# Splitting the score and value matmuls into 64-row halves and placing the second value half after the next batch's scores

A Trainium2 kernel in Tile, reviewed for correctness before it was run.

## The reference

~~~python
import numpy as np
import jax
import jax.numpy as jnp
def _softmax(x, axis=-1):
    return jax.nn.softmax(x, axis=axis)
def _gelu(x):
    return jax.nn.gelu(x, approximate=True)
def _silu(x):
    return jax.nn.silu(x)
def _sigmoid(x):
    return jax.nn.sigmoid(x)
def _layernorm(x, axis=-1, eps=1e-05):
    m = jnp.mean(x, axis=axis, keepdims=True)
    v = jnp.var(x, axis=axis, keepdims=True)
    return (x - m) / jnp.sqrt(v + eps)
def _scatter_add(tgt, idx, src, axis=0):
    return tgt.at[idx].add(src)
def _segment_sum(src, seg, n):
    return jax.ops.segment_sum(src, seg, n)
kernel_name = 'mk_cond_resid_d1_seqx_r2_bb4d94'
def setup_inputs(seed: int=0):
    np.random.seed(seed)
    _w = jnp.asarray
    def _rec_inputs():
        import jax
        import jax.numpy as jnp
        _rk = jax.random.key(seed)
        x = -0.0002928 + 1 * jax.random.normal(jax.random.fold_in(_rk, 1), (64, 128, 512), jnp.float32)
        _lenS = 128 - jax.random.randint(jax.random.fold_in(_rk, 7), (64,), 0, max(1, 128 // 4) + 1, jnp.int32)
        _lenS2 = 128 - jax.random.randint(jax.random.fold_in(_rk, 8), (64,), 0, max(1, 128 // 4) + 1, jnp.int32)
        fside_16xSxS_0 = -5.72187e-05 + 0.999849 * jax.random.normal(jax.random.fold_in(_rk, 11), (16, 128, 128), jnp.float32)
        cond_64 = -0.0265395 + 0.99382 * jax.random.normal(jax.random.fold_in(_rk, 13), (64, 64), jnp.float32)
        _validS = jnp.arange(128)[None, :] < _lenS[:, None]
        _validS2 = jnp.arange(128)[None, :] < _lenS2[:, None]
        _causal = jnp.tril(jnp.ones((128, 128), dtype=bool))
        mask_BxS_bk0 = jnp.logical_not(jnp.broadcast_to(_validS[:, :], (64, 128)))
        return (x, fside_16xSxS_0, cond_64, mask_BxS_bk0)
    x, fside_16xSxS_0, cond_64, mask_BxS_bk0 = _rec_inputs()
    def _L0_cond_setup():
        import jax, jax.numpy as jnp
        import numpy as np
        B, N, DIM, H, DH = (2, 1024, 512, 16, 64)
        INNER = H * DH
        EPS = 1e-05
        def layernorm(x, g):
            mean = jnp.mean(x, axis=-1, keepdims=True)
            var = jnp.var(x, axis=-1, keepdims=True)
            return (x - mean) * jax.lax.rsqrt(var + EPS) * g
        key = jax.random.key(seed)
        ks = jax.random.split(key, 10)
        x = jax.random.normal(ks[0], (B, N, DIM), dtype=jnp.float32)
        attn_bias = jax.random.normal(ks[1], (H, N, N), dtype=jnp.float32)
        mask = jax.random.randint(ks[2], (B, N), 0, 2).astype(bool)
        g_in = jnp.ones((DIM,), dtype=jnp.float32)
        null_attn_bias = jax.random.normal(ks[3], (H,), dtype=jnp.float32)
        null_kv = jax.random.normal(ks[4], (2, DH), dtype=jnp.float32)
        Wq = jax.random.normal(ks[5], (DIM, INNER), dtype=jnp.float32) * 0.02
        Wkv = jax.random.normal(ks[6], (DIM, 2 * DH), dtype=jnp.float32) * 0.02
        Wo = jax.random.normal(ks[7], (INNER, DIM), dtype=jnp.float32) * 0.02
        g_out = jnp.ones((DIM,), dtype=jnp.float32)
        return {'x': x, 'attn_bias': attn_bias, 'mask': mask, 'g_in': g_in, 'null_attn_bias': null_attn_bias, 'null_kv': null_kv, 'Wq': Wq, 'Wkv': Wkv, 'Wo': Wo, 'g_out': g_out}
    _L0_cond_all = _L0_cond_setup()
    _L0_cond_in = {k: v for k, v in _L0_cond_all.items() if k in ('g_in', 'null_attn_bias', 'Wq', 'Wkv', 'Wo', 'g_out')}
    del _L0_cond_all
    return {'x': x, 'fside_16xSxS_0': fside_16xSxS_0, 'cond_64': cond_64, 'mask_BxS_bk0': mask_BxS_bk0, 'L0_cond_g_in': _L0_cond_in['g_in'], 'L0_cond_null_attn_bias': _L0_cond_in['null_attn_bias'], 'L0_cond_Wq': _L0_cond_in['Wq'], 'L0_cond_Wkv': _L0_cond_in['Wkv'], 'L0_cond_Wo': _L0_cond_in['Wo'], 'L0_cond_g_out': _L0_cond_in['g_out']}
def reference(x, fside_16xSxS_0, cond_64, mask_BxS_bk0, L0_cond_g_in, L0_cond_null_attn_bias, L0_cond_Wq, L0_cond_Wkv, L0_cond_Wo, L0_cond_g_out):
    import jax
    import jax.numpy as jnp
    def _L0_cond_ref(x, attn_bias, mask, g_in, null_attn_bias, null_kv, Wq, Wkv, Wo, g_out):
        import jax, jax.numpy as jnp
        import numpy as np
        B, N, DIM, H, DH = (2, 1024, 512, 16, 64)
        INNER = H * DH
        EPS = 1e-05
        def layernorm(x, g):
            mean = jnp.mean(x, axis=-1, keepdims=True)
            var = jnp.var(x, axis=-1, keepdims=True)
            return (x - mean) * jax.lax.rsqrt(var + EPS) * g
        b, n, _ = x.shape
        scale = DH ** (-0.5)
        xn = layernorm(x, g_in)
        q = (xn @ Wq).reshape(b, n, H, DH).transpose(0, 2, 1, 3) * scale
        kv = xn @ Wkv
        k, v = (kv[..., :DH], kv[..., DH:])
        nk = jnp.broadcast_to(null_kv[0], (b, 1, DH))
        nv = jnp.broadcast_to(null_kv[1], (b, 1, DH))
        k = jnp.concatenate([nk, k], axis=1)
        v = jnp.concatenate([nv, v], axis=1)
        sim = jnp.einsum('bhid,bjd->bhij', q, k)
        null_col = jnp.broadcast_to(null_attn_bias[:, None, None], (H, n, 1))
        bias = jnp.concatenate([null_col, attn_bias], axis=-1)
        sim = sim + bias
        neg = -jnp.finfo(sim.dtype).max
        j = n + 1
        causal_mask = jnp.triu(jnp.ones((n, j), dtype=bool), k=j - n + 1)
        sim = jnp.where(causal_mask, neg, sim)
        mask_p = jnp.pad(mask, ((0, 0), (1, 0)), constant_values=True)
        sim = jnp.where(mask_p[:, None, None, :], sim, neg)
        attn = jax.nn.softmax(sim, axis=-1)
        out = jnp.einsum('bhij,bjd->bhid', attn, v)
        out = out.transpose(0, 2, 1, 3).reshape(b, n, INNER)
        out = out @ Wo
        return layernorm(out, g_out)
    x = x + _L0_cond_ref(x, fside_16xSxS_0, mask_BxS_bk0, L0_cond_g_in, L0_cond_null_attn_bias, cond_64, L0_cond_Wq, L0_cond_Wkv, L0_cond_Wo, L0_cond_g_out)
    return x
_drawn_inputs = setup_inputs
def setup_inputs(seed=0):
    import zlib
    import numpy as np
    out = dict(_drawn_inputs(seed))
    spreads = {'L0_cond_g_in': (1.0, 0.2), 'L0_cond_g_out': (1.0, 0.2)}
    factors = {}
    for name, (base, spread) in spreads.items():
        noise = np.random.default_rng([zlib.crc32(name.encode()), seed]).standard_normal(out[name].shape)
        drawn = base * np.exp(spread * noise) if base else spread * noise
        out[name] = jnp.asarray(drawn.astype(out[name].dtype))
    for name, factor in factors.items():
        out[name] = (out[name] * factor).astype(out[name].dtype)
    return out
~~~

## The kernel before

This version passed the check below.

~~~python
from contextlib import ExitStack
import concourse.bass as bass
import concourse.tile as tile
from concourse import mybir
from concourse.masks import make_identity
from concourse._compat import with_exitstack
FP = mybir.dt.float32
U8 = mybir.dt.uint8
AF = mybir.ActivationFunctionType
ALU = mybir.AluOpType
AX = mybir.AxisListType
PSUM = bass.MemoryType.PSUM
@with_exitstack
def kernel_body(
    ctx: ExitStack,
    tc: tile.TileContext,
    x: bass.AP,
    attn_bias: bass.AP,
    cond: bass.AP,
    mask: bass.AP,
    g_in: bass.AP,
    null_bias: bass.AP,
    w_q: bass.AP,
    w_kv: bass.AP,
    w_o: bass.AP,
    g_out: bass.AP,
    out: bass.AP,
):
    nc = tc.nc
    B, N, DIM = x.shape
    H = attn_bias.shape[0]
    DH = w_kv.shape[1] // 2
    P = 128
    KC = DIM // P
    NC = H // 2
    HC = NC // 2
    GB = 4
    NG = B // GB
    TOK = GB * N
    KVN = 2 * DH + H
    Q = 32
    NQ = P // Q
    NF = NC // 2
    R8 = 2 * NF
    NL = DH
    ROW = 1 + NL + N + 1
    LK, UK = slice(1, 1 + NL), slice(1 + NL, 1 + NL + N)
    assert NQ == GB and NQ == KC
    EPS = 1e-5
    NEG = -1.0e38
    XB = 3
    assert N == P and DH == 64 and TOK == 512
    ctx.enter_context(tc.manual_schedule())
    const = ctx.enter_context(tc.tile_pool(name="const", bufs=1))
    ps_s = ctx.enter_context(tc.tile_pool(name="ps_s", bufs=1, space=PSUM))
    ps_q = ctx.enter_context(tc.tile_pool(name="ps_q", bufs=1, space=PSUM))
    ps_y = ctx.enter_context(tc.tile_pool(name="ps_y", bufs=1, space=PSUM))
    ps_w = ctx.enter_context(tc.tile_pool(name="ps_w", bufs=2, space=PSUM))
    xp = ctx.enter_context(tc.tile_pool(name="xp", bufs=XB))
    rp = ctx.enter_context(tc.tile_pool(name="rp", bufs=2))
    xs, res, m8s = {}, {}, {}
    def load_x(m):
        g, t = divmod(m, GB)
        xs[m] = xp.tile([P, DIM], FP, tag="x", name=f"x_{m}")
        if g < 2:
            nc.sync.dma_start(out=xs[m], in_=x[m])
        else:
            nc.sync.dma_start(
                out=xs[m], in_=x[g * GB : (g + 1) * GB, t * Q : (t + 1) * Q, :]
            )
    def load_res(b):
        res[b] = rp.tile([P, DIM], FP, tag="res", name=f"res_{b}")
        nc.sync.dma_start(out=res[b], in_=x[b])
    gp = ctx.enter_context(tc.tile_pool(name="gp", bufs=2))
    def loads_late(n):
        if 1 <= n and not plain(n - 1):
            load_res(n - 1)
        if 0 <= n and plain(n):
            load_res(n)
        for m in (n + 13, n + 14):
            if m < B and (m > 2 * GB + 2) == (m == n + 14):
                load_x(m)
    def load_mask(g):
        m8s[g] = gp.tile([P, TOK], U8, tag="m8", name=f"m8_{g}")
        nc.sync.dma_start(
            out=m8s[g],
            in_=mask[g * GB : (g + 1) * GB].rearrange("b n -> (b n)").partition_broadcast(P),
        )
    wq = const.tile([P, KC, H * DH], FP, name="wq")
    gin = const.tile([P, KC], FP, name="gin")
    gin8 = const.tile([P, KC], FP, name="gin8")
    wkv = const.tile([P, KC, KVN], FP, name="wkv")
    nkb = const.tile([P, DH], FP, name="nkb")
    nvb = const.tile([P, DH], FP, name="nvb")
    nv2 = const.tile([P, 1], FP, name="nv2")
    nbh = const.tile([P, H], FP, name="nbh")
    biasp = const.tile([P, R8, NL + N], FP, name="biasp")
    wo = const.tile([P, NC, DIM], FP, name="wo")
    gob = const.tile([P, DIM], FP, name="gob")
    wq_r = w_q.rearrange("(kc p) f -> p kc f", p=P)
    for m in range(XB):
        load_x(m)
    xs[XB] = rp.tile([P, DIM], FP, tag="res", name=f"x_{XB}")
    nc.sync.dma_start(out=xs[XB], in_=x[XB])
    nc.scalar.dma_start(out=gin, in_=g_in.rearrange("(kc p) -> p kc", p=P))
    for kc in (2, 0):
        nc.scalar.dma_start(out=wq[:, kc, :], in_=wq_r[:, kc, :])
    for kc in (3, 1):
        nc.sync.dma_start(out=wq[:, kc, :], in_=wq_r[:, kc, :])
    nc.sync.dma_start(out=nkb, in_=cond[0].partition_broadcast(P))
    nc.sync.dma_start(
        out=wkv[:, :, 0 : 2 * DH], in_=w_kv.rearrange("(kc p) f -> p kc f", p=P)
    )
    def load_second():
        nc.sync.dma_start(out=nbh, in_=null_bias.partition_broadcast(P))
        nc.sync.dma_start(out=nvb, in_=cond[1].partition_broadcast(P))
        load_mask(0)
        for m in (4, 5, 6):
            load_x(m)
        load_bias(1)
        for r in range(2):
            nc.sync.dma_start(
                out=nv2[r * DH : (r + 1) * DH, :], in_=cond[1].unsqueeze(1)
            )
    def load_bias(u):
        rows = slice(u * DH, (u + 1) * DH)
        bias_r = attn_bias.rearrange("(u f r) i j -> u r i f j", u=2, r=2)[u]
        for r in range(2):
            rf = slice(r * NF, (r + 1) * NF)
            nc.sync.dma_start(out=biasp[rows, rf, 0:NL], in_=bias_r[r, 0:DH, :, 0:NL])
            nc.sync.dma_start(out=biasp[rows, rf, NL:], in_=bias_r[r, DH:N])
    def causal(u):
        rows = slice(0, P if u else DH)
        for keys, base in ((slice(0, NL), -DH * u), (slice(NL, NL + N), DH - DH * u)):
            nc.gpsimd.affine_select(
                biasp[rows, :, keys],
                biasp[rows, :, keys],
                pattern=[[0, R8], [-1, keys.stop - keys.start]],
                compare_op=ALU.is_ge,
                fill=NEG,
                base=base,
                channel_multiplier=1,
            )
    def load_late():
        nc.sync.dma_start(out=wo, in_=w_o.rearrange("(c p) e -> p c e", p=P))
        nc.sync.dma_start(out=gob, in_=g_out.partition_broadcast(P))
    ident = const.tile([P, P], FP, name="ident")
    make_identity(nc, ident)
    nhalf = const.tile([P, 1], FP, name="nhalf")
    nc.gpsimd.memset(nhalf, -0.5)
    nc.gpsimd.memset(biasp[0:DH], 0.0)
    warm = const.tile([P, 1], FP, name="warm")
    nc.scalar.activation(warm, nhalf, AF.Exp)
    aTb = const.tile([P, 6, R8, Q], FP, name="aTb")
    vnb = const.tile([P, DH + H], FP, name="vnb")
    sp = ctx.enter_context(tc.tile_pool(name="sp", bufs=2))
    bp = ctx.enter_context(tc.tile_pool(name="bp", bufs=2))
    hp = ctx.enter_context(tc.tile_pool(name="hp", bufs=2))
    small = ctx.enter_context(tc.tile_pool(name="small", bufs=4))
    dp = ctx.enter_context(tc.tile_pool(name="dp", bufs=2, space=bass.MemoryType.DRAM))
    xT, qT, kT, vs, nv, mneg = {}, {}, {}, {}, {}, {}
    stats = {}
    def norm_stats(m):
        st = small.tile([P, 6], FP, tag="st", name=f"st_{m}")
        nc.vector.bn_stats(st, xs[m])
        mv = small.tile([P, 2], FP, tag="mv", name=f"mv_{m}")
        nc.vector.bn_aggr(mv, st)
        rstd = small.tile([P, 1], FP, tag="rstd", name=f"rstd_{m}")
        nc.vector.tensor_scalar(rstd, mv[:, 1:2], EPS, None, ALU.add)
        nc.gpsimd.tensor_tensor(rstd, rstd, nhalf, ALU.pow)
        stats[m] = mv, rstd
    def norm_apply(m):
        mv, rstd = stats.pop(m)
        xm = xs[m]
        if m < GB:
            nc.vector.tensor_scalar(
                xm, xm, mv[:, 0:1], rstd, ALU.subtract, ALU.mult
            )
        else:
            nmr = small.tile([P, 1], FP, tag="nmr", name=f"nmr_{m}")
            nc.vector.tensor_scalar(nmr, mv[:, 0:1], rstd, -1.0, ALU.mult, ALU.mult)
            nc.scalar.activation(xm, xm, AF.Identity, bias=nmr, scale=rstd)
    def norm_T(m):
        g, t = divmod(m, GB)
        if t == 0:
            xT[g] = gp.tile([P, GB, KC, N], FP, tag="xT", name=f"xT_{g}")
        xh = xs.pop(m)
        pt = ps_w.tile([P, KC, P], FP, tag="w", name=f"pxT_{m}")
        for kc in range(KC):
            nc.tensor.transpose(pt[:, kc, :], xh[:, kc * P : (kc + 1) * P], ident)
        nc.scalar.copy(xT[g][:, t], pt)
    xbs = {}
    def tokens_T(m):
        g, t = divmod(m, GB)
        if t == 0:
            xbs[g] = hp.tile([P, NQ, KC, NQ, Q], FP, tag="xb", name=f"xb_{g}", bufs=1)
        nc.vector.transpose(
            xbs[g][:, :, :, t, :].rearrange("p j c q -> p c j q"),
            xs.pop(m).rearrange("p (c j k) -> p c j k", c=KC, k=Q),
        )
    xds = {}
    def tokens_out(g):
        xds[g] = dp.tile([P, NQ, KC * NQ * Q], FP, tag="xd", name=f"xd_{g}")
        nc.sync.dma_start(
            out=xds[g], in_=xbs.pop(g).rearrange("p j c t q -> p j (c t q)")
        )
    def tokens_in(g):
        xT[g] = gp.tile([P, GB, KC, N], FP, tag="xT", name=f"xT_{g}")
        xd = xds.pop(g).rearrange("(i p) j e -> j p i e", p=Q)
        for j in range(NQ):
            nc.sync.dma_start(
                out=xT[g][j * Q : (j + 1) * Q].rearrange("p i c n -> p i (c n)"),
                in_=xd[j],
            )
    ktok = {}
    def kv_mm(m, pkv=None):
        g, t = divmod(m, GB)
        if pkv is None:
            pkv = ps_w.tile([P, KVN], FP, tag="w", name=f"pkv_{m}")
        for kc in range(KC):
            nc.tensor.matmul(
                pkv,
                xT[g][:, t, kc, :],
                wkv[:, kc, :],
                start=(kc == 0),
                stop=(kc == KC - 1),
            )
        return pkv
    def kv_out(m, pkv):
        g, t = divmod(m, GB)
        k = bp.tile([P, 2, DH], FP, tag="ktok", name=f"ktok_{m}")
        nc.vector.tensor_copy(k, pkv[:, 0:DH].unsqueeze(1).broadcast_to([P, 2, DH]))
        ktok[m] = k
        if t == 0:
            vs[g] = hp.tile([P, GB, DH + H], FP, tag="vs", name=f"vs_{g}", bufs=3)
        nc.vector.tensor_tensor(vs[g][:, t, :], pkv[:, DH:], vnb, ALU.add)
    def nulls_move(g, ts):
        if ts.start == 0:
            nv[g] = hp.tile([P, GB, DH + H], FP, tag="nv", name=f"nv_{g}")
        lo, hi = slice(0, DH), slice(DH, P)
        n1, n0 = slice(DH, DH + R8), slice(DH + R8, DH + H)
        nc.scalar.copy(nv[g][lo, ts, n1], vs[g][lo, ts, n0])
        nc.scalar.copy(nv[g][hi, ts, n0], vs[g][hi, ts, n1])
        nc.sync.dma_start(
            out=nv[g][hi, ts, 0 : DH + R8], in_=vs[g][lo, ts, 0 : DH + R8]
        )
        nc.sync.dma_start(out=nv[g][lo, ts, n0], in_=vs[g][hi, ts, n0])
    def k_T(m, pk=None):
        if pk is None:
            pk = ps_w.tile([P, N], FP, tag="w", name=f"pkT_{m}")
        nc.tensor.transpose(pk, ktok.pop(m).rearrange("p r d -> p (r d)"), ident)
        return pk
    def kT_out(m, pk):
        kT[m] = hp.tile([P, N], FP, tag="kT", name=f"kT_{m}", bufs=6)
        nc.vector.tensor_copy(kT[m], pk)
    HK, HT, HF = KC // 2, TOK // 2, H * DH // 2
    lo_k, hi_k = slice(0, HK), slice(HK, KC)
    lo_t, hi_t = slice(0, HT), slice(HT, TOK)
    wS = const.tile([P, 3, HK, HF], FP, name="wS")
    a11, a12 = wq[:, lo_k, 0:HF], wq[:, hi_k, 0:HF]
    a21, a22 = wq[:, lo_k, HF:], wq[:, hi_k, HF:]
    s1, s2, s4 = (wS[:, i] for i in range(3))
    s3 = a21
    xS, prod, kept = {}, {}, {}
    def q_tile(g):
        qT[g] = gp.tile([P, NF, GB, 2, 2, DH], FP, tag="qT", name=f"qT_{g}")
    def q_part(g, c, lo=0, hi=GB):
        return qT[g][:, c % NF, lo:hi, :, c // NF, :]
    def q_plain(g, c):
        if c == 0:
            q_tile(g)
        pq = ps_q.tile([P, TOK], FP, tag="ac"[c % 2], name=f"pq_{g}_{c}")
        for kc in (2, 0, 3, 1):
            nc.tensor.matmul(
                pq,
                wq[:, kc, c * P : (c + 1) * P],
                xT[g][:, :, kc, :],
                start=(kc == 2),
                stop=(kc == 1),
            )
        nc.scalar.copy(
            q_part(g, c), pq.rearrange("p (t h i) -> p t h i", t=GB, h=2)
        )
    def weight_sums():
        nc.vector.tensor_tensor(s1, a21, a22, ALU.add)
        nc.vector.tensor_tensor(s2, s1, a11, ALU.subtract)
        nc.vector.tensor_tensor(s4, a12, s2, ALU.subtract)
    def weight_sum_3():
        nc.gpsimd.tensor_tensor(s3, a11, a21, ALU.subtract)
    def token_sum(g, k):
        xS[g, k] = gp.tile([P, GB // 2, HK, N], FP, tag=f"xS{k}", name=f"xS{k}_{g}", bufs=1)
        lo, hi = xT[g][:, 0 : GB // 2], xT[g][:, GB // 2 :]
        b11, b12 = lo[:, :, lo_k], hi[:, :, lo_k]
        b21, b22 = lo[:, :, hi_k], hi[:, :, hi_k]
        p, m = {
            1: (b12, b11),
            2: (b22, xS.get((g, 1))),
            3: (b22, b12),
            4: (b21, xS.get((g, 2))),
        }[k]
        nc.gpsimd.tensor_tensor(xS[g, k], p, m, ALU.subtract)
    def product(g, f, k, pool, tag, start=True):
        if start:
            prod[tag] = pool.tile([P, HT], FP, tag=tag, name=f"p{tag}_{g}_{f}_{k}")
        lo, hi = xT[g][:, 0 : GB // 2], xT[g][:, GB // 2 :]
        t1, t2, t3, t4 = (xS.get((g, i)) for i in range(1, 5))
        w, t = {
            1: (a11, lo[:, :, lo_k]),
            2: (a12, lo[:, :, hi_k]),
            3: (s4, hi[:, :, hi_k]),
            4: (a22, t4),
            5: (s1, t1),
            6: (s2, t2),
            7: (s3, t3),
        }[k]
        for kc in range(HK):
            nc.tensor.matmul(
                prod[tag],
                w[:, kc, f * P : (f + 1) * P],
                t[:, :, kc, :],
                start=(start and kc == 0),
                stop=(kc == HK - 1),
                skip_group_check=not start,
            )
    def keep(tag, name):
        kept[name] = bp.tile([P, HT], FP, tag=f"k{name}", name=f"k{name}", bufs=1)
        nc.scalar.copy(kept[name], prod[tag])
    def q_out(g, c, toks, tag, name=None):
        lo = toks.start // N
        o = q_part(g, c, lo, lo + 2)
        p = prod[tag].rearrange("p (t h i) -> p t h i", t=2, h=2)
        if name is None:
            nc.scalar.copy(o, p)
        else:
            k = kept.pop(name).rearrange("p (t h i) -> p t h i", t=2, h=2)
            nc.vector.tensor_tensor(o, p, k, ALU.add)
    S, nmax, rsum = {}, {}, {}
    def mask_neg(g):
        mneg[g] = gp.tile([P, GB, NL + N], FP, tag="mneg", name=f"mneg_{g}", bufs=1)
        m8 = m8s.pop(g).rearrange("p (t j) -> p t j", t=GB)
        for keys, m in ((slice(0, NL), m8[:, :, 0:NL]), (slice(NL, NL + N), m8)):
            nc.vector.tensor_scalar(
                mneg[g][:, :, keys], m, 0.0, NEG, ALU.is_equal, ALU.mult
            )
    def bias_add(b):
        g, t = divmod(b, GB)
        S[b] = sp.tile([P, R8, ROW], FP, tag="s", name=f"s_{b}")
        nc.gpsimd.tensor_tensor(
            S[b][:, :, 1 : ROW - 1],
            biasp,
            mneg[g][:, t].unsqueeze(1).broadcast_to([P, R8, NL + N]),
            ALU.add,
        )
    def null_copy(b):
        g, t = divmod(b, GB)
        nc.gpsimd.tensor_copy(
            S[b][:, :, 0 : ROW : ROW - 1],
            nv[g][:, t, DH:].rearrange("p (k e) -> p e k", k=2),
        )
    KEYS = LK, UK
    WITH_NULL = slice(0, 1 + NL), slice(1 + NL, ROW)
    def scores(b, hf):
        g, t = divmod(b, GB)
        nk = N if hf == 1 else NL
        ps = ps_s.tile([P, 2, NF, N], FP, tag="s", name=f"ps_{b}_{hf}")
        pv = ps.rearrange("p r f j -> p r (f j)")[:, :, 0 : NF * nk].rearrange(
            "p r (f j) -> p r f j", f=NF
        )
        for f in range(NF):
            if hf == 1:
                for r in range(2):
                    rows = slice(r * DH, (r + 1) * DH)
                    nc.tensor.matmul(
                        pv[:, r, f, :],
                        qT[g][rows, f, t, 1].rearrange("p u i -> p (u i)"),
                        kT[b][rows, :],
                        start=True,
                        stop=True,
                    )
            else:
                for r in range(2):
                    rows = slice(r * DH, (r + 1) * DH)
                    for u in range(2):
                        nc.tensor.matmul(
                            pv[u * DH : (u + 1) * DH, r, f, :],
                            qT[g][rows, f, t, 0, u],
                            kT[b][rows, 0:NL],
                            start=True,
                            stop=True,
                        )
        pss[b, hf] = pv
    pss = {}
    def scores_add(b, hf):
        sv = S[b][:, :, KEYS[hf]].rearrange("p (r f) j -> p r f j", r=2)
        nc.vector.tensor_tensor(sv, pss.pop((b, hf)), sv, ALU.add)
    def scores_max(b, hf):
        if hf == 0:
            nmax[b] = small.tile([P, 2, R8], FP, tag="nmax", name=f"nmax_{b}")
        nc.vector.tensor_reduce(
            nmax[b][:, hf], S[b][:, :, WITH_NULL[hf]], AX.X, ALU.max, negate=True
        )
    def exps(b, hf, lo=0, hi=R8):
        if hf == 0 and lo == 0:
            rsum[b] = small.tile([P, 2, R8], FP, tag="rsum", name=f"rsum_{b}")
        for k in range(lo, hi):
            row = S[b][:, k, WITH_NULL[hf]]
            nc.scalar.activation(
                row,
                row,
                AF.Exp,
                bias=nmax[b][:, hf, k : k + 1],
                accum_out=rsum[b][:, hf, k : k + 1],
            )
    def exps_half(b, hf):
        exps(b, hf)
        rinv(b, hf)
        scale(b, hf)
    rinvs = {}
    def rinv(b, hf):
        rinvs[b, hf] = small.tile([P, R8], FP, tag="rinv", name=f"rinv_{b}_{hf}")
        nc.vector.reciprocal(rinvs[b, hf], rsum[b][:, hf])
    def scale(b, hf):
        sv = S[b][:, :, KEYS[hf]]
        nc.gpsimd.tensor_tensor(
            sv,
            sv,
            rinvs.pop((b, hf)).unsqueeze(2).broadcast_to([P, R8, sv.shape[2]]),
            ALU.mult,
        )
    oT, ys = {}, {}
    sbs = {}
    B2 = B - 8
    aTbs = [aTb]
    def second_aTb():
        aTb2 = hp.tile([P, 6, R8, Q], FP, tag="xb", name="aTb2", bufs=1)
        nc.gpsimd.memset(aTb2, 0.0)
        aTbs.append(aTb2)
    def aT_of(b):
        return aTbs[b % 2 if b >= B2 else 0]
    def blocks_T(b):
        sb = hp.tile([P, 6, R8, Q], FP, tag="sb", name=f"sb_{b}", bufs=1)
        nc.vector.transpose(
            sb.rearrange("p j e q -> p e j q"),
            S[b][:, :, 1 : ROW - 1].rearrange("p e (j k) -> p e j k", k=Q),
        )
        sbs[b] = sb
    def blocks_move(b, take=None):
        sb = sbs[b] if take == 0 else sbs.pop(b)
        count = 0
        for u in range(2):
            for i in range(2):
                src = slice((2 * u + i) * Q, (2 * u + i + 1) * Q)
                for j in range(3 + i):
                    count += 1
                    if take is not None and count % 2 != take:
                        continue
                    dst = slice(j * Q, (j + 1) * Q)
                    jL = j - 2 * u
                    jU, iU = 2 + j, 2 + 2 * u + i
                    if 0 <= jL <= i:
                        js, is_ = slice(jL, jU + 1, jU - jL), slice(i, iU + 1, iU - i)
                    else:
                        js, is_ = slice(jU, jU + 1), slice(iU, iU + 1)
                    queue = nc.scalar if take == 1 else nc.sync
                    queue.dma_start(
                        out=aT_of(b)[dst, is_].rearrange("p s e q -> p s (e q)"),
                        in_=sb[src, js].rearrange("p s e q -> p s (e q)"),
                    )
    def attn_T_pe(b):
        for r in range(2):
            rf = slice(r * NF, (r + 1) * NF)
            pt = ps_q.tile([P, NF, N], FP, tag="ac"[r], name=f"paT_{b}_{r}")
            for f in range(NF):
                nc.tensor.transpose(pt[:, f, :], S[b][:, r * NF + f, UK], ident)
            to = aT_of(b)[:, 2:, rf, :].rearrange("p s f q -> p f s q")
            pt = pt.rearrange("p f (s q) -> p f s q", q=Q)
            if r == 0:
                nc.vector.tensor_copy(to, pt)
            else:
                nc.scalar.copy(to, pt)
        pt = ps_q.tile([P, R8, DH], FP, tag="a", name=f"paL_{b}")
        for k in range(R8):
            for u in range(2):
                rows = slice(u * DH, (u + 1) * DH)
                nc.tensor.matmul(
                    pt[rows, k, :],
                    S[b][rows, k, LK],
                    ident[rows, rows],
                    start=True,
                    stop=True,
                )
        nc.vector.tensor_copy(
            aT_of(b)[:, 0:2].rearrange("p s e q -> p e s q"),
            pt.rearrange("p e (s q) -> p e s q", q=Q),
        )
    def values(b):
        g, t = divmod(b, GB)
        oT[b] = bp.tile([P, NC, N], FP, tag="oT", name=f"oT_{b}")
        po = [
            ps_w.tile([P, 2, 2, NF, Q], FP, tag="w", name=f"po_{b}_{u}")
            for u in range(2)
        ]
        lo, hi = slice(0, DH), slice(DH, P)
        parts = [
            (0, 0, lo, vs[g][lo, t, 0:DH], slice(0, 2)),
            (1, 0, hi, nv[g][hi, t, 0:DH], slice(0, 2)),
            (0, 1, slice(0, P), vs[g][:, t, 0:DH], slice(2, 4)),
            (1, 1, slice(0, P), vs[g][:, t, 0:DH], slice(4, 6)),
        ]
        for u, half, rows, vals, slots in parts:
            for r in range(2):
                nc.tensor.matmul(
                    po[u][r * DH : (r + 1) * DH, half],
                    vals,
                    aT_of(b)[rows, slots, r * NF : (r + 1) * NF],
                    start=True,
                    stop=True,
                )
        for u in range(2):
            nc.scalar.activation(
                oT[b][:, u * NF : (u + 1) * NF, :].rearrange(
                    "p f (s q) -> p s f q", q=Q
                ),
                po[u].rearrange("p h i f q -> p (h i) f q"),
                AF.Identity,
                bias=nv2,
            )
    def out_mm(b):
        py = ps_w.tile([P, DIM], FP, tag="w", name=f"py_{b}")
        for c in range(NC):
            nc.tensor.matmul(
                py, oT[b][:, c, :], wo[:, c, :], start=(c == 0), stop=(c == NC - 1)
            )
        ys[b] = py
    HE = DIM // 2
    P_LAST = B - 7
    lo_e, hi_e = slice(0, HE), slice(HE, DIM)
    lo_c, hi_c = slice(0, HC), slice(HC, NC)
    wT = const.tile([P, 4, HC, HE], FP, name="wT")
    e11, e12 = wo[:, lo_c, lo_e], wo[:, lo_c, hi_e]
    e21, e22 = wo[:, hi_c, lo_e], wo[:, hi_c, hi_e]
    yS = {}
    def paired(p):
        return 1 <= p <= P_LAST and p % 2 == 1
    def plain(b):
        return not (paired(b) or paired(b - 1))
    def out_weight_sum(k):
        p, m = ((e12, e11), (e22, wT[:, 0]), (e22, e12), (e21, wT[:, 1]))[k]
        nc.gpsimd.tensor_tensor(wT[:, k], p, m, ALU.subtract)
    def out_sums(p):
        yS[p] = bp.tile([P, HC, N], FP, tag="yS", name=f"yS_{p}", bufs=1)
        h11, h12 = oT[p][:, lo_c], oT[p][:, hi_c]
        h21, h22 = oT[p + 1][:, lo_c], oT[p + 1][:, hi_c]
        nc.gpsimd.tensor_tensor(yS[p], h21, h22, ALU.add)
        nc.gpsimd.tensor_tensor(h21, h11, h21, ALU.subtract)
        nc.gpsimd.tensor_tensor(h11, yS[p], h11, ALU.subtract)
        nc.gpsimd.tensor_tensor(h12, h12, h11, ALU.subtract)
    def out_product(p, k, pool, tag, start=True):
        key = "y" + tag
        if start:
            prod[key] = pool.tile([P, HE], FP, tag=tag, name=f"py{tag}_{p}_{k}")
        a, b = oT[p], oT[p + 1] if p + 1 in oT else None
        h, w = {
            1: lambda: (a[:, lo_c], e11),
            2: lambda: (a[:, hi_c], e21),
            3: lambda: (a[:, hi_c], e22),
            4: lambda: (b[:, hi_c], wT[:, 3]),
            5: lambda: (yS[p], wT[:, 0]),
            6: lambda: (a[:, lo_c], wT[:, 1]),
            7: lambda: (b[:, lo_c], wT[:, 2]),
        }[k]()
        for c in range(HC):
            nc.tensor.matmul(
                prod[key],
                h[:, c, :],
                w[:, c, :],
                start=(start and c == 0),
                stop=(c == HC - 1),
                skip_group_check=not start,
            )
    def out_keep(tag, name, slot):
        kept[name] = bp.tile([P, HE], FP, tag=f"k{slot}", name=f"k{name}", bufs=1)
        if name == "yu2":
            nc.vector.tensor_copy(kept[name], prod["y" + tag])
        else:
            nc.scalar.copy(kept[name], prod["y" + tag])
    def out_part(b, e, tag, name=None):
        if b not in ys:
            ys[b] = hp.tile([P, DIM], FP, tag="y", name=f"y_{b}", bufs=3)
        o = ys[b][:, lo_e if e == 0 else hi_e]
        if name is None:
            nc.scalar.copy(o, prod["y" + tag])
        else:
            nc.vector.tensor_tensor(o, prod["y" + tag], kept.pop(name), ALU.add)
    yn = {}
    def pair_stats(b):
        st = small.tile([P, 6], FP, tag="st", name=f"sto_{b}")
        nc.vector.bn_stats(st, ys[b])
        mv = small.tile([P, 2], FP, tag="mvo", name=f"mvo_{b}")
        nc.vector.bn_aggr(mv, st)
        rstd = small.tile([P, 1], FP, tag="rstdo", name=f"rstdo_{b}")
        nc.vector.tensor_scalar(rstd, mv[:, 1:2], EPS, None, ALU.add)
        yn[b] = mv, rstd
    def pair_pow(b):
        nc.gpsimd.tensor_tensor(yn[b][1], yn[b][1], nhalf, ALU.pow)
    def pair_norm(b):
        mv, rstd = yn.pop(b)
        nmr = small.tile([P, 1], FP, tag="nmro", name=f"nmro_{b}")
        nc.vector.tensor_scalar(nmr, mv[:, 0:1], rstd, -1.0, ALU.mult, ALU.mult)
        yn[b] = ps_y.tile([P, DIM], FP, tag="Y", name=f"yn_{b}")
        nc.scalar.activation(yn[b], ys[b], AF.Identity, bias=nmr, scale=rstd)
    def pair_residual(b):
        z = yn.pop(b)
        nc.vector.tensor_tensor(z, z, gob, ALU.mult)
        nc.vector.tensor_tensor(ys[b], z, res.pop(b), ALU.add)
    def out_stats(b):
        st = small.tile([P, 6], FP, tag="st", name=f"sto_{b}")
        nc.vector.bn_stats(st, ys[b])
        mv = small.tile([P, 2], FP, tag="mvo", name=f"mvo_{b}")
        nc.vector.bn_aggr(mv, st)
        rstd = small.tile([P, 1], FP, tag="rstdo", name=f"rstdo_{b}")
        nc.vector.tensor_scalar(rstd, mv[:, 1:2], EPS, None, ALU.add)
        nc.gpsimd.tensor_tensor(rstd, rstd, nhalf, ALU.pow)
        y = hp.tile([P, DIM], FP, tag="y", name=f"y_{b}", bufs=3)
        nc.vector.scalar_tensor_tensor(
            y, ys.pop(b), mv[:, 0:1], gob, ALU.subtract, ALU.mult
        )
        if b == B - 1:
            nc.vector.scalar_tensor_tensor(y, y, rstd, res.pop(b), ALU.mult, ALU.add)
        else:
            yr[b] = y, rstd
        ys[b] = y
    yr = {}
    def residual(b):
        y, rstd = yr.pop(b)
        nc.scalar.activation(y, y, AF.Copy, scale=rstd)
        nc.gpsimd.tensor_tensor(y, y, res.pop(b), ALU.add)
    def store(b):
        nc.sync.dma_start(out=out[b], in_=ys.pop(b))
    def weights_q(kc):
        if kc < 2:
            nc.vector.tensor_scalar(
                wq[:, kc, :], wq[:, kc, :], gin8[:, kc : kc + 1], None, ALU.mult
            )
        else:
            nc.scalar.activation(
                wq[:, kc, :], wq[:, kc, :], AF.Copy, scale=gin8[:, kc : kc + 1]
            )
    prods = {}
    def null_order(out, heads):
        for u in range(2):
            nc.vector.tensor_copy(
                out[:, (1 - u) * R8 : (2 - u) * R8].rearrange("p (r f) -> p r f", r=2),
                heads[:, u * R8 : (u + 1) * R8].rearrange("p (f r) -> p r f", r=2),
            )
    def weights_kv_prod(kc):
        prods[kc] = sp.tile([P, H, DH], FP, tag="s", name=f"prod_{kc}")
        nc.gpsimd.tensor_tensor(
            prods[kc],
            wq[:, kc, :].rearrange("p (h d) -> p h d", d=DH),
            nkb.unsqueeze(1).broadcast_to([P, H, DH]),
            ALU.mult,
        )
    def weights_kv(kc):
        nc.vector.tensor_scalar(
            wkv[:, kc, 0 : 2 * DH], wkv[:, kc, 0 : 2 * DH], gin[:, kc : kc + 1], None, ALU.mult
        )
        nq = small.tile([P, H], FP, tag="nq", name=f"nq_{kc}")
        nc.vector.tensor_reduce(nq, prods.pop(kc), AX.X, ALU.add)
        null_order(wkv[:, kc, 2 * DH :], nq)
    def step(n):
        def ok(b, end=B):
            return 0 <= b < end
        qg, part = divmod(n + 6, GB)
        mkv, mk, mb = n + 6, n + 5, n + 11
        mns = [m for m in (n + 10, n + 12) if ok(m) and (m >= 2 * GB) == (m == n + 12)]
        q, f = ok(qg, NG), part
        last_g, last_f = divmod(n + 5, GB)
        fast, last = q and qg > 0, 0 < last_g < NG
        p12, p4, p5673 = n - 1, n - 3, n - 2
        first, third, second = paired(p12), paired(p4), paired(p5673)
        one = ok(n - 1) and plain(n - 1)
        fill = n <= 0
        soft = ok(n + 1) and not fill
        if part == 0 and ok(qg + 1, NG) and n + 6 >= 0:
            load_mask(qg + 1)
        if second:
            out_sums(p5673)
        elif ok(n + 2) and n >= 0:
            bias_add(n + 2)
            null_copy(n + 2)
        if third:
            pair_pow(p4)
        for m in mns:
            norm_stats(m)
        if fast and f == 0 and fill:
            for k in range(1, 5):
                token_sum(qg, k)
            if n == -2:
                weight_sum_3()
        if n == -4:
            bias_add(0)
            bias_add(1)
        if ok(n + 2) and n < 0:
            null_copy(n + 2)
        if third:
            out_product(p4, 4, ps_y, "X", start=False)
        if one:
            out_mm(n - 1)
            out_stats(n - 1)
        if fast:
            if f == 0:
                q_tile(qg)
            if n % 2:
                product(qg, f, 2, ps_w, "w")
        if last:
            product(last_g, last_f, 4, ps_q, "a", start=False)
        if soft:
            exps(n + 1, 0, 0, 4)
        if third:
            out_part(p4 + 1, 0, "X")
        if last:
            q_out(last_g, HC + last_f, lo_t, "a")
            product(last_g, last_f, 3, ps_q, "c", start=False)
            q_out(last_g, last_f, hi_t, "c", "u2")
        if third:
            pair_stats(p4 + 1)
        if 2 * GB <= mb < B:
            tokens_T(mb)
            if (mb + 1) % GB == 0:
                tokens_out(mb // GB)
        if (n + 7) % GB == 0 and 2 <= (n + 7) // GB < NG:
            tokens_in((n + 7) // GB)
        if soft:
            exps(n + 1, 0, 4)
            rinv(n + 1, 0)
            scale(n + 1, 0)
        if third:
            pair_pow(p4 + 1)
        if fast and f == 0 and not fill:
            for k in range(1, 3):
                token_sum(qg, k)
        if second and ok(n + 2):
            bias_add(n + 2)
            null_copy(n + 2)
        if ok(n + 1) and fill:
            exps_half(n + 1, 0)
        if part == 3 and ok(n + 3):
            nulls_move((n + 3) // GB, slice(0, GB - 1))
        if part == 0 and ok(n + 2):
            nulls_move((n + 2) // GB, slice(GB - 1, GB))
        if first:
            out_product(p12, 1, ps_y, "X")
        if fast and n % 2 == 0:
            product(qg, f, 2, ps_w, "w")
        elif q and not fast:
            q_plain(qg, 2 * f)
        if soft:
            exps(n + 1, 1, 0, 2)
        if third:
            pair_norm(p4)
            pair_residual(p4)
        if second:
            out_product(p5673, 5, ps_y, "Y")
            out_keep("Y", "yp5", "u3")
        if first:
            out_keep("X", "yp1", "p1")
            out_product(p12, 2, ps_w, "w")
            out_part(p12, 0, "w", "yp1")
        if soft:
            exps(n + 1, 1, 2, 4)
        if soft and not second:
            exps(n + 1, 1, 4, 6)
        if fast:
            product(qg, f, 1, ps_q, "a")
            keep("a", "p1")
            if n == 0:
                blocks_move(0, take=1)
            q_out(qg, f, lo_t, "w", "p1")
        if soft and not second:
            exps(n + 1, 1, 6)
            rinv(n + 1, 1)
            scale(n + 1, 1)
        if third:
            pair_norm(p4 + 1)
        if second:
            out_product(p5673, 6, ps_y, "X", start=False)
            out_keep("X", "yu2", "yu2")
        if soft and second:
            exps(n + 1, 1, 4)
            rinv(n + 1, 1)
            scale(n + 1, 1)
        for m in mns:
            norm_apply(m)
        if fast and f == 0 and not fill:
            for k in range(3, 5):
                token_sum(qg, k)
        if fast:
            product(qg, f, 5, ps_q, "c")
        if second:
            out_product(p5673, 7, ps_y, "X", start=False)
            out_part(p5673 + 1, 1, "X", "yp5")
            out_product(p5673, 3, ps_y, "Y", start=False)
            if part == 3 and q:
                mask_neg(qg)
            out_part(p5673, 1, "Y", "yu2")
        if ok(n + 1) and fill:
            exps(n + 1, 1)
        if one:
            residual(n - 1)
        if ok(n + 2):
            scores(n + 2, 0)
            scores_add(n + 2, 0)
            if ok(n + 1) and fill:
                rinv(n + 1, 1)
                scale(n + 1, 1)
        if third:
            pair_residual(p4 + 1)
        if soft and n + 1 < B - 2:
            blocks_T(n + 1)
        if ok(n + 2):
            scores_max(n + 2, 0)
        if n == 0:
            blocks_T(1)
        if n == B - 2:
            attn_T_pe(n)
        if ok(n):
            values(n)
        elif fast:
            product(qg, f, 6, ps_q, "a", start=False)
            keep("a", "u2")
        if n + 1 in sbs:
            blocks_move(n + 1)
        if ok(n + 2):
            scores(n + 2, 1)
            scores_add(n + 2, 1)
            scores_max(n + 2, 1)
        if fast and ok(n):
            product(qg, f, 6, ps_q, "a", start=False)
            keep("a", "u2")
        elif q and not fast:
            q_plain(qg, 2 * f + 1)
        if n + 10 < 2 * GB:
            norm_T(n + 10)
        if ok(mkv) and mkv >= GB - 1:
            pk = ps_w.tile([P, KVN + N], FP, tag="w", name=f"pk_{mkv}")
            k_T(mk, pk[:, KVN:])
            kv_mm(mkv, pk[:, 0:KVN])
        if one:
            store(n - 1)
        if third:
            store(p4)
            store(p4 + 1)
        loads_late(n)
        if fast:
            product(qg, f, 7, ps_q, "a", start=False)
            keep("a", "u3")
            q_out(qg, HC + f, hi_t, "c", "u3")
        if second:
            pair_stats(p5673)
        if ok(mkv) and mkv >= GB - 1:
            kT_out(mk, pk[:, KVN:])
            kv_out(mkv, pk[:, 0:KVN])
        if ok(mk) and not ok(mkv):
            kT_out(mk, k_T(mk))
        if n == -1:
            blocks_T(0)
            blocks_move(0, take=0)
        if 0 <= n < 4:
            out_weight_sum(n)
        if n == B2 - 2:
            second_aTb()
        if n == -4:
            for m in range(GB - 1):
                kv_out(m, kv_mm(m))
                if m:
                    kT_out(m - 1, k_T(m - 1))
        if part == 3 and 0 < qg < NG and not second:
            mask_neg(qg)
    def keep_busy(k):
        pb = ps_s.tile([P, P], FP, tag="s", name="busy")
        for _ in range(k):
            nc.tensor.matmul(pb, ident, ident, start=True, stop=True)
    nc.vector.tensor_scalar(gin8, gin, DH**-0.5, None, ALU.mult)
    norm_stats(0)
    norm_stats(1)
    norm_apply(0)
    norm_T(0)
    norm_stats(2)
    norm_apply(1)
    norm_T(1)
    norm_stats(3)
    norm_apply(2)
    norm_T(2)
    keep_busy(8)
    norm_apply(3)
    norm_T(3)
    keep_busy(10)
    load_second()
    weights_q(2)
    weights_q(0)
    weights_q(3)
    weights_q(1)
    nc.gpsimd.memset(aTb, 0.0)
    for kc in range(2):
        weights_kv_prod(kc)
    nc.vector.tensor_scalar(vnb[:, 0:DH], nvb, -1.0, None, ALU.mult)
    null_order(vnb[:, DH:], nbh)
    causal(1)
    load_bias(0)
    for n in range(-6, B - 1):
        step(n)
        if n == -6:
            for kc in range(2):
                weights_kv(kc)
            for kc in range(2, KC):
                weights_kv_prod(kc)
            load_late()
        if n == -5:
            for kc in range(2, KC):
                weights_kv(kc)
            causal(0)
            mask_neg(0)
            weight_sums()
    load_res(B - 1)
    attn_T_pe(B - 1)
    values(B - 1)
    out_mm(B - 2)
    out_stats(B - 2)
    residual(B - 2)
    store(B - 2)
    out_mm(B - 1)
    out_stats(B - 1)
    store(B - 1)
_INS = [
    "x",
    "fside_16xSxS_0",
    "cond_64",
    "mask_BxS_bk0",
    "L0_cond_g_in",
    "L0_cond_null_attn_bias",
    "L0_cond_Wq",
    "L0_cond_Wkv",
    "L0_cond_Wo",
    "L0_cond_g_out",
]
_OUTS = [((64, 128, 512), "float32")]
def kernel(**inputs):
    import numpy as _np
    import concourse.bacc as _bacc
    import concourse.tile as _tile
    from concourse import mybir as _mybir
    from concourse.bass_utils import run_bass_kernel_spmd as _run
    nc = _bacc.Bacc("TRN2", target_bir_lowering=False, num_devices=1)
    arrays, args = {}, []
    for name in _INS:
        a = _np.ascontiguousarray(inputs[name])
        arrays[f"in_{name}_dram"] = a
        args.append(nc.dram_tensor(f"in_{name}_dram", a.shape, _mybir.dt.from_np(a.dtype), kind="ExternalInput").ap())
    for i, (shape, dtype) in enumerate(_OUTS):
        dt = _mybir.dt.from_np(_np.dtype(dtype))
        args.append(nc.dram_tensor(f"out_{i}_dram", shape, dt, kind="ExternalOutput").ap())
    with _tile.TileContext(nc) as tc:
        kernel_body(tc, *args)
    r = _run(nc, [arrays], core_ids=[0])
    got = tuple(r.results[0][f"out_{i}_dram"] for i in range(len(_OUTS)))
    return got[0]
~~~

## The change

The upper-half score matmuls now use 64-column query pieces, like the lower half, so they form a regular pattern over row and column tiles of the PE array. The 128-key value product is cut into two 64-key products per head half. The first is issued in `values` and the second accumulates in `values_end`, after the scores of batch n+2. Each stage pairs a `lo` product into one PSUM bank with a `hi` product into the other, so that the row tiles can overlap.

~~~diff
--- before.py
+++ after.py
@@ -366,29 +366,18 @@
         pv = ps.rearrange("p r f j -> p r (f j)")[:, :, 0 : NF * nk].rearrange(
             "p r (f j) -> p r f j", f=NF
         )
         for f in range(NF):
-            if hf == 1:
-                for r in range(2):
-                    rows = slice(r * DH, (r + 1) * DH)
+            for r in range(2):
+                rows = slice(r * DH, (r + 1) * DH)
+                for u in range(2):
                     nc.tensor.matmul(
-                        pv[:, r, f, :],
-                        qT[g][rows, f, t, 1].rearrange("p u i -> p (u i)"),
-                        kT[b][rows, :],
+                        pv[u * DH : (u + 1) * DH, r, f, :],
+                        qT[g][rows, f, t, hf, u],
+                        kT[b][rows, 0:nk],
                         start=True,
                         stop=True,
                     )
-            else:
-                for r in range(2):
-                    rows = slice(r * DH, (r + 1) * DH)
-                    for u in range(2):
-                        nc.tensor.matmul(
-                            pv[u * DH : (u + 1) * DH, r, f, :],
-                            qT[g][rows, f, t, 0, u],
-                            kT[b][rows, 0:NL],
-                            start=True,
-                            stop=True,
-                        )
         pss[b, hf] = pv
     pss = {}
     def scores_add(b, hf):
         sv = S[b][:, :, KEYS[hf]].rearrange("p (r f) j -> p r f j", r=2)
@@ -492,31 +481,41 @@
         nc.vector.tensor_copy(
             aT_of(b)[:, 0:2].rearrange("p s e q -> p e s q"),
             pt.rearrange("p e (s q) -> p e s q", q=Q),
         )
-    def values(b):
-        g, t = divmod(b, GB)
+    pos = {}
+    def value_mm(b, u, half, keys, vals, slots, start=True):
+        for r in range(2):
+            nc.tensor.matmul(
+                pos[b][u][r * DH : (r + 1) * DH, half],
+                vals[keys, b % GB, 0:DH],
+                aT_of(b)[keys, slots, r * NF : (r + 1) * NF],
+                start=start,
+                stop=True,
+                skip_group_check=not start,
+            )
+    lo, hi = slice(0, DH), slice(DH, P)
+    def values(b, split):
+        g = b // GB
         oT[b] = bp.tile([P, NC, N], FP, tag="oT", name=f"oT_{b}")
-        po = [
+        pos[b] = [
             ps_w.tile([P, 2, 2, NF, Q], FP, tag="w", name=f"po_{b}_{u}")
             for u in range(2)
         ]
-        lo, hi = slice(0, DH), slice(DH, P)
-        parts = [
-            (0, 0, lo, vs[g][lo, t, 0:DH], slice(0, 2)),
-            (1, 0, hi, nv[g][hi, t, 0:DH], slice(0, 2)),
-            (0, 1, slice(0, P), vs[g][:, t, 0:DH], slice(2, 4)),
-            (1, 1, slice(0, P), vs[g][:, t, 0:DH], slice(4, 6)),
-        ]
-        for u, half, rows, vals, slots in parts:
-            for r in range(2):
-                nc.tensor.matmul(
-                    po[u][r * DH : (r + 1) * DH, half],
-                    vals,
-                    aT_of(b)[rows, slots, r * NF : (r + 1) * NF],
-                    start=True,
-                    stop=True,
-                )
+        value_mm(b, 0, 0, lo, vs[g], slice(0, 2))
+        value_mm(b, 1, 0, hi, nv[g], slice(0, 2))
+        if split:
+            value_mm(b, 0, 1, lo, vs[g], slice(2, 4))
+            value_mm(b, 1, 1, hi, vs[g], slice(4, 6))
+        else:
+            value_mm(b, 0, 1, slice(0, P), vs[g], slice(2, 4))
+            value_mm(b, 1, 1, slice(0, P), vs[g], slice(4, 6))
+    def values_end(b, split):
+        g = b // GB
+        if split:
+            value_mm(b, 1, 1, lo, vs[g], slice(4, 6), start=False)
+            value_mm(b, 0, 1, hi, vs[g], slice(2, 4), start=False)
+        po = pos.pop(b)
         for u in range(2):
             nc.scalar.activation(
                 oT[b][:, u * NF : (u + 1) * NF, :].rearrange(
                     "p f (s q) -> p s f q", q=Q
@@ -823,10 +822,11 @@
         if n == 0:
             blocks_T(1)
         if n == B - 2:
             attn_T_pe(n)
+        split = ok(n + 2)
         if ok(n):
-            values(n)
+            values(n, split)
         elif fast:
             product(qg, f, 6, ps_q, "a", start=False)
             keep("a", "u2")
         if n + 1 in sbs:
@@ -834,8 +834,10 @@
         if ok(n + 2):
             scores(n + 2, 1)
             scores_add(n + 2, 1)
             scores_max(n + 2, 1)
+        if ok(n):
+            values_end(n, split)
         if fast and ok(n):
             product(qg, f, 6, ps_q, "a", start=False)
             keep("a", "u2")
         elif q and not fast:
@@ -923,9 +925,10 @@
             mask_neg(0)
             weight_sums()
     load_res(B - 1)
     attn_T_pe(B - 1)
-    values(B - 1)
+    values(B - 1, False)
+    values_end(B - 1, False)
     out_mm(B - 2)
     out_stats(B - 2)
     residual(B - 2)
     store(B - 2)
~~~

## The check

The check is the build for the chip, then a run in the instruction-level simulator with its race detector on. The run must end, and the outputs must be finite and agree with the reference within bounds. The ways it can end:

A. it passes
B. a data race: two accesses to the same memory (SBUF, PSUM or DRAM) that nothing orders, a PSUM bank conflict among them
C. a semaphore race: a wait that different increments can meet, or an increment or clear that is not ordered with a wait and can change what the wait sees
D. deadlock or hang: instructions wait on each other for ever, whether the build finds the cycle, the simulator stops, or the run times out
E. NaN or inf turns up in an output or on the way
F. wrong values: finite, but they differ from the reference by more than the check allows
G. a read of memory that was never written or still holds another tile's data, or an access out of bounds
H. the build refuses the kernel: no space, an operand or instruction that the hardware rules do not allow, or a check of the builder such as low-precision accumulation
I. the chip stops the program with an error

## The review, before the run

**Scores.** For `hf == 1` the two `u` pieces replace one 128-column stationary operand. `qT[g][rows, f, t, hf, u]` is [64, 64] and `kT[b][rows, 0:nk]` is [64, 128]. The output `pv[u * DH : (u + 1) * DH, r, f, :]` covers the same cells as before. Each `r` owns one 2 KiB bank (4·128 fp32), so the two row tiles never write the same bank. Safe.

**PSUM bits for the split values.** Each `po` tile is 2·2·4·32 = 512 fp32, which is one bank. The order per bank is half 0 with start, half 1 with start, then half 1 with `start=False`. The Trainium skill's PSUM page says a starting matmul clears the bits of the whole bank in its quadrants and leaves the data. Half 0 keeps its finished data, half 1's bits are set, and the late product adds. Each `r` writes its own two quadrants. Safe.

**Row tiles.** In `values`, `lo` goes to `po[0]` and `hi` to `po[1]`. In `values_end` the pairing is swapped, with the scores in between. No two neighbouring row tiles share a bank.

**Slots.** `po` holds both `ps_w` slots until `values_end`. Only `blocks_move`, `scores` (`ps_s`), `scores_add` and `scores_max` lie between, and none allocates from `ps_w`. No slot cycle. `skip_group_check=not start` follows the form already used in `product`.

**Names.** `lo, hi` at body level are shadowed by locals or parameters wherever other functions use those names. `pos` is filled and popped once per batch. The last two batches use `split=False`, which issues all products in `values`.

**The attention buffer `aT`.** This is the place that deserves the least trust. The trace order in `step(n)` is:
1. `values(n, split)`
2. `if n + 1 in sbs: blocks_move(n + 1)`
3. `scores(n + 2, 1)` with its add and max
4. `values_end(n, split)`

`aT_of(b)` is `aTbs[b % 2 if b >= B2 else 0]`, with B2 = 64 − 8 = 56. For every n from 0 to 55, batches n and n+1 therefore use the same `aTb`. Previously all reads for batch n preceded `blocks_move(n + 1)`. Now `values_end(n)` still reads `aT_of(n)[lo, 4:6]` and `[hi, 2:4]` after it.

The question is whether `blocks_move` writes those cells. Upper blocks go to partition block `j` and slot `iU = 2 + 2 * u + i`:
- u=1 with j=0,1 fills partitions 0–63, slots 4 and 5. This is all of the first late operand.
- u=0 with j=2 (i=0,1) and j=3 (i=1) fills partitions 64–127, slots 2 and 3. The only block left out is the causal zero.

Both late operands are replaced completely, apart from that zero block.

`n + 1 in sbs` holds on these trips. `blocks_T(n + 1)` runs earlier in the step when `soft and n + 1 < B - 2`, and `blocks_T(1)` runs at n = 0.

Tile orders accesses as traced. The DMAs wait for the reads in `values(n)`, and the late matmuls wait for the DMAs. There is no race and no cycle: the DMAs depend only on `blocks_T(n + 1)` and on earlier accesses. The late matmuls then multiply batch n's values by batch n+1's attention weights.

For queries 64–127, one head half gets keys 64–127 from the wrong batch, and the other gets keys 0–63 from the wrong batch. The weights are finite probabilities, so nothing becomes NaN. The result goes through `wo` and a layer norm, so the error is of the order of the output itself in batches 0–55. Only from n = 56, where the two buffers alternate, is the order harmless.

**Uninitialised reads.** `aTb` is cleared by `nc.gpsimd.memset(aTb, 0.0)` and then filled. Safe.

Chances: A 3%, B 2%, C 0.5%, D 1.5%, E 0.5%, F 91%, G 0.5%, H 1%, I 0%.

Forecast: F

## The result

The version failed with a data race.

~~~text
PsumBankConflict: PSUM bank conflict (core 0): PE WRITE(po_56_1_11725) and the earlier PE WRITE(po_56_1_11725) both use PSUM bank 7, partitions 0-31, and nothing orders them: the earlier instruction is PE instruction #4532 and engine PE is only synchronized with PE instructions through #4525. PSUM collision: two Tensor Engine matmuls from different row tiles (stationary operands at SBUF partitions 64 and 0, tiling mode 64x64) write the same PSUM bank quadrant (partitions 0-63 and 0-63) without ordering. The PE array runs different row tiles of one tiling mode concurrently; on trn2 this is NRT error 1004 (PSUM_COLLISION) at 4 or more fp32 columns per matmul and silently wrong sums at 1-2 columns. Order the two with a semaphore wait, or put them on different banks. (neuron-cc's scheduler fences such pairs, in a pass concourse does not run; Tile serializes the accesses to each PSUM bank.)
Prior Instruction I-11732 :  PE Matmult out=[dt.float32@po_56_1_11725_set+256:[[512, 64], [1, 256]]] in=[dt.float32@aTb_117_set+99328:[[1536, 64], [256, 2], [1, 128]], dt.float32@vs_14_10696_set+20480:[[320, 64], [1, 64]]] start_tensor_calc=True stop_tensor_calc=True tile_size=(64, 64) tile_position=(64, 0) 
Current Instruction I-11767 :  PE Matmult out=[dt.float32@po_56_1_11725_set+256:[[512, 64], [1, 256]]] in=[dt.float32@aTb_117_set+1024:[[1536, 64], [256, 2], [1, 128]], dt.float32@vs_14_10696_set:[[320, 64], [1, 64]]] start_tensor_calc=False stop_tensor_calc=True tile_size=(64, 64) tile_position=(0, 0) 
~~~

## The repair

A later version passed the same check. Against the failing version:

~~~diff
--- before.py
+++ after.py
@@ -506,6 +506,8 @@
         if split:
             value_mm(b, 0, 1, lo, vs[g], slice(2, 4))
             value_mm(b, 1, 1, hi, vs[g], slice(4, 6))
+            done = small.tile([P, 1], FP, tag="done", name=f"done_{b}")
+            nc.vector.tensor_copy(done, pos[b][1][:, 1, 0, 0, 0:1])
         else:
             value_mm(b, 0, 1, slice(0, P), vs[g], slice(2, 4))
             value_mm(b, 1, 1, slice(0, P), vs[g], slice(4, 6))
@@ -813,6 +815,11 @@
             if ok(n + 1) and fill:
                 rinv(n + 1, 1)
                 scale(n + 1, 1)
+        if n == B - 2:
+            attn_T_pe(n)
+        split = ok(n + 2)
+        if ok(n):
+            values(n, split)
         if third:
             pair_residual(p4 + 1)
         if soft and n + 1 < B - 2:
@@ -821,22 +828,17 @@
             scores_max(n + 2, 0)
         if n == 0:
             blocks_T(1)
-        if n == B - 2:
-            attn_T_pe(n)
-        split = ok(n + 2)
-        if ok(n):
-            values(n, split)
-        elif fast:
+        if not ok(n) and fast:
             product(qg, f, 6, ps_q, "a", start=False)
             keep("a", "u2")
-        if n + 1 in sbs:
-            blocks_move(n + 1)
         if ok(n + 2):
             scores(n + 2, 1)
             scores_add(n + 2, 1)
             scores_max(n + 2, 1)
         if ok(n):
             values_end(n, split)
+        if n + 1 in sbs:
+            blocks_move(n + 1)
         if fast and ok(n):
             product(qg, f, 6, ps_q, "a", start=False)
             keep("a", "u2")
~~~

## Which parts matter

Each of these was run through the same check:

- only the part of the repair at lines 509 to 509 (from `else:`) of the failing version: gave wrong values ("output 0 (64, 128, 512): relative error 1.954e-01 (under 2e-2 is asked for); farthest at (37, 122, 465): -1.0637950897216797 for 5.736867427825928")
- only the part of the repair at lines 816 to 816 (from `if third:`) of the failing version: failed with a data race, as before
- only the part of the repair at lines 840 to 840 (from `if fast and ok(n):`) of the failing version: failed with a data race, as before
- the repair without its part at lines 509 to 509 (from `else:`) of the failing version: failed with a data race, as before
- the repair without its part at lines 824 to 833 (from `if n == B - 2:`) of the failing version: gave wrong values ("output 0 (64, 128, 512): relative error 1.954e-01 (under 2e-2 is asked for); farthest at (37, 122, 465): -1.0637950897216797 for 5.736867427825928")
- the repair without its part at lines 840 to 840 (from `if fast and ok(n):`) of the failing version: gave wrong values ("output 0 (64, 128, 512): relative error 2.455e-01 (under 2e-2 is asked for); farthest at (61, 119, 181): -4.145823001861572 for 2.9628732204437256")

## Why

**The fault.** With `split`, each half-1 PSUM region is written by two matmuls from different row tiles, and at batch 56 nothing orders the second write after the first. For `pos[b][1]` the two lines are:

- `value_mm(b, 1, 1, hi, vs[g], slice(4, 6))` in `values`, rows 64–127 of the PE array;
- `value_mm(b, 1, 1, lo, vs[g], slice(4, 6), start=False)` in `values_end`, rows 0–63.

These are the two printed instructions, with `tile_position=(64, 0)` and `(0, 0)`, the same output and r = 0.

**The numbers.** The tile name `po_56_1` gives b = 56, so n = 56. `values` issues eight matmuls, and the reported earlier one is the seventh. If one matmul is one PE instruction, #4532 is the seventh, #4526 the first, and #4525 the last matmul of `scores(58, 0)`.

That matches the one wait in between. `ps_s` has one slot, so `scores(58, 1)` waits for `scores_add(58, 0)`, which waited for those lower scores. PE is therefore known to be complete only up to #4525. The 17 matmuls between the two writes add distance but no wait that reaches the first write.

**Why batch 56 comes first (by reading).** For n below 56, `blocks_move(n + 1)` writes the same `aTb`. Its DMAs issue in order from one queue; some overwrite cells that `values(n)` reads and wait for those reads, and the late matmuls read cells that DMAs queued behind those wrote. That chain orders the two writes, while also replacing batch n's weights.

At n = 56 the move writes the other buffer, because `b % 2 if b >= B2 else 0` gives 1 for batch 57. The chain is gone and the bare pair shows. The race stopped the run before outputs were compared.

**The second fault.** The runs confirm it: the late products read attention weights that `blocks_move(n + 1)` has already overwritten.

**The repair.**

- The `done` tile and its `nc.vector.tensor_copy` remove the race. The copy reads column 0 of half 1 on all 128 partitions, so it waits for both early `hi` matmuls. The late `lo` matmul accumulates into that column, so it waits for the copy. `pos[b][0]` is covered too: its early writes precede the `hi` pair, its late ones follow the `lo` pair, and the Trainium skill's TensorE page says matmuls complete in program order. The ordering is real, although `done` is never read.
- Moving `blocks_move(n + 1)` behind `values_end` cures the wrong values. It takes two parts: the removal at 824–833 and the addition at 840.

**What the runs decide.** The part at 509 alone turns the race into wrong values, 1.954e-01. The repair without it still races. Keeping the old block at 824–833 gives the same 1.954e-01, since the early move remains. Leaving out 840 gives 2.455e-01, because the removed move is not put back. The part at 840 alone changes nothing: the old move has already popped `sbs`.

**Not settled.** Moving `values` ahead of `pair_residual` and `blocks_T` does not cure the race: the repair without 509 includes the move and still races. The part at 816 alone does not test the move, since it keeps the old call and issues `values` twice. Whether the move is needed is not shown. By reading, the `done` lines plus the moved `blocks_move` should be enough (not run). The message "as before" for the repair without 509 does not print which batch it names.

## On a chip

The Trainium skill's PSUM page reports that TensorE writes from different row tiles of one mode into one bank and quadrant raise error 1004 at four or more fp32 columns when they run together; here there are 256. Whether these two would overlap on a chip, with 17 matmuls between them, is not shown. The overwritten attention weights would, by the code, give wrong results in batches 0–55 regardless.

## The review in hindsight

The review found a real fault, the early `blocks_move`, and the run with only the part at 509 confirms it. It missed the race, which ends the check first.

The step that went wrong is "No two neighbouring row tiles share a bank." It checked only adjacent instructions and took the scores in between as a separator. Program order on PE does not keep different row tiles from running at the same time. The question was which wait lies between `value_mm(b, 1, 1, hi, ...)` and the late `value_mm(b, 1, 1, lo, ..., start=False)` on the same `pos[b][1]`. At batch 56 the only wait comes from the `ps_s` slot, and it reaches back to the lower scores, before `values`.

The review also wrote "Only from n = 56, where the two buffers alternate, is the order harmless." That is right for the data. It is also the trip where the DMAs stop ordering the two PSUM writes, and asking what else those DMAs had ordered would have shown it. The PSUM paragraph checked the written bits correctly, but not the concurrency of the two writers.

## What to carry to other kernels

When a contraction is split over PE row tiles of one tiling mode and the halves accumulate into one PSUM bank quadrant, find the semaphore wait or explicit drain between the two writes; other matmuls in between do not count. Check how far back each such wait reaches, by naming the last matmul it proves complete. Where a buffer switches from shared to alternating, look at the first trip after the switch, because a dependency through the shared buffer may have been supplying the order. A run can hold two faults, so ask which one the check meets first.
